# A change to a kernel

A Trainium2 kernel in Tile for eight cores. Each change is traced through the code before it is run; then its result is given, and at the end why.

## The reference

~~~python
import numpy as np
import jax
import jax.numpy as jnp
def _softmax(x, axis=-1):
    return jax.nn.softmax(x, axis=axis)
def _gelu(x):
    return jax.nn.gelu(x, approximate=True)
def _silu(x):
    return jax.nn.silu(x)
def _sigmoid(x):
    return jax.nn.sigmoid(x)
def _layernorm(x, axis=-1, eps=1e-05):
    m = jnp.mean(x, axis=axis, keepdims=True)
    v = jnp.var(x, axis=axis, keepdims=True)
    return (x - m) / jnp.sqrt(v + eps)
def _scatter_add(tgt, idx, src, axis=0):
    return tgt.at[idx].add(src)
def _segment_sum(src, seg, n):
    return jax.ops.segment_sum(src, seg, n)
kernel_name = 'mk_rec_standalone_d1_rec_r8_53cfa7'
def setup_float32(seed: int=0):
    np.random.seed(seed)
    _w = jnp.asarray
    def _rec_inputs():
        import jax
        import jax.numpy as jnp
        _rk = jax.random.key(0)
        r_x = -0.000392918 + 0.999932 * jax.random.normal(jax.random.fold_in(_rk, 1), (2048, 32, 64), jnp.float32)
        return r_x
    r_x = _rec_inputs()
    def _L0_rec_setup():
        import jax, jax.numpy as jnp
        import numpy as np
        BATCH = 1024
        NUM_FIELDS = 32
        EMBED_DIM = 64
        NUM_IX = NUM_FIELDS * (NUM_FIELDS - 1) // 2
        key = jax.random.key(0)
        kx, kk = jax.random.split(key)
        x = jax.random.normal(kx, (BATCH, NUM_FIELDS, EMBED_DIM), dtype=jnp.float32)
        fan = EMBED_DIM + EMBED_DIM
        limit = float(np.sqrt(6.0 / fan))
        kernel = jax.random.uniform(kk, (EMBED_DIM, NUM_IX, EMBED_DIM), dtype=jnp.float32, minval=-limit, maxval=limit)
        return {'x': x, 'kernel': kernel}
    _L0_rec_all = _L0_rec_setup()
    _L0_rec_in = {k: v for k, v in _L0_rec_all.items() if k in ('kernel',)}
    del _L0_rec_all
    return {'r_x': r_x, 'L0_rec_kernel': _L0_rec_in['kernel']}
def reference_float32(r_x, L0_rec_kernel):
    import jax
    import jax.numpy as jnp
    def _L0_rec_ref(x, kernel):
        import jax, jax.numpy as jnp
        import numpy as np
        BATCH = 1024
        NUM_FIELDS = 32
        EMBED_DIM = 64
        NUM_IX = NUM_FIELDS * (NUM_FIELDS - 1) // 2
        num_fields = x.shape[1]
        row, col = np.triu_indices(num_fields, k=1)
        p = x[:, row]
        q = x[:, col]
        out = jnp.einsum('bni,oni,bno->bn', p, kernel, q)
        return out
    y = _L0_rec_ref(r_x, L0_rec_kernel)
    return y
_drawn_inputs = setup_float32
def setup_float32(seed=0):
    import zlib
    import numpy as np
    out = dict(_drawn_inputs(seed))
    spreads = {}
    factors = {}
    for name, (base, spread) in spreads.items():
        noise = np.random.default_rng([zlib.crc32(name.encode()), seed]).standard_normal(out[name].shape)
        drawn = base * np.exp(spread * noise) if base else spread * noise
        out[name] = jnp.asarray(drawn.astype(out[name].dtype))
    for name, factor in factors.items():
        out[name] = (out[name] * factor).astype(out[name].dtype)
    return out
def setup_inputs():
    return {k: jnp.asarray(v).astype(jnp.bfloat16) for k, v in setup_float32(0).items()}
def reference(**inputs):
    out = reference_float32(**{k: v.astype(jnp.float32) for k, v in inputs.items()})
    return jax.tree.map(lambda v: v.astype(jnp.bfloat16), out)
~~~

## The kernel

This version passes the check below.

~~~python
import concourse.bass as bass
import concourse.tile as tile
from concourse import mybir
from concourse.masks import make_identity
from concourse.replica_groups import get_cc_xor_peer_info
F, E, B = 32, 64, 256
NIX = F * (F - 1) // 2
BF = mybir.dt.bfloat16
FP = mybir.dt.float32
MUL = mybir.AluOpType.mult
ET = mybir.EngineType
CHUNKS = [(13, 12, 14, 15, 9, 8, 7, 6), (3, 2, 1, 0), (5, 4), (11, 10)]
XP = ((0, 8), (8, 12), (12, 14), (14, 16))
HEAD = [[(13, 1), (13, 2)], [(12, 2), (12, 3)], [(12, 1), (14, 1)]]
def n0(r):
    return r * (F - 1) - r * (r - 1) // 2
def nof(r, c):
    return n0(r) + c - r - 1
def input_shard_spec():
    return {"r_x": (("core_a", "core_b", "hbm"), None, None)}
class Group:
    def __init__(self, ci):
        self.ci = ci
        self.cells = {}
        self.diag = False
def plan_chunk(ci, ks):
    ds = sorted({k // 2 for k in ks})
    last = ci == len(CHUNKS) - 1
    def group(tiles):
        g = Group(ci)
        for jj, (k, j) in enumerate(tiles):
            for h in range(2):
                g.cells[(h, jj)] = ("p", k, 2 * k + 2 * j + h)
        return g
    head = [[group(t)] for t in HEAD] if ci == 0 else []
    quads, lones, twos, ones = [], [], [], []
    for k in ks[4:] if ci == 0 else ks:
        t = [(k, j) for j in range(1, 16 - k)]
        if ci == 0:
            t.sort(reverse=True)
        while len(t) >= 4:
            quads.append([group(t[0:2]), group(t[2:4])])
            t = t[4:]
        if len(t) >= 2:
            twos.append(t[:2])
            t = t[2:]
        ones += t
        if len(twos) == 2:
            lo, hi = sorted(twos)
            twos = []
            quads.append([group([lo[0], hi[0]]), group([lo[1], hi[1]])])
    lones += [group(t) for t in twos]
    ones.sort(key=lambda t: ks.index(t[0]))
    lones += [group(sorted(ones[i:i + 2])) for i in range(0, len(ones), 2)]
    g = Group(ci)
    g.diag = True
    for i, d in enumerate(ds):
        g.cells[(i // 2, i % 2)] = ("d", d, None)
    lones.insert(0 if last else len(lones), g)
    items = head + quads + [[q] for q in lones]
    groups = [q for it in items for q in it]
    segs, w, col = [], 0, {}
    for d in ds:
        lo, hi = n0(4 * d), n0(4 * d + 4)
        if segs and segs[-1][1] == lo:
            segs[-1] = (segs[-1][0], hi, segs[-1][2])
        else:
            segs.append((lo, hi, w))
        for n in range(lo, hi):
            col[n] = w + n - lo
        w += hi - lo
    return groups, col, w, segs, items
UNITS = """
0 1 3 5 56 62 17 16 18 41+39 21 13 20 46 33 35+31 25+30 34 45 40+38 32 19+22 43 14+15 36 24 44 12+9 37 49 10
57 27+29 47 54+52 58 53+51 42 7+8 6 61 23 63 59+60 64 4 48+50 11 55 26+28 2
"""
ORDER = """
m0 c0 t12 m1 k12 t8 x0 k8 m2 c1 x1 M3 c2 m4 r1 x2 c4 x50 m8 c8 M5 m6 m7 p45 x3 r3 x45 t4 c6 m10 r2 x39 c7 c10
m11 k4 t0 m9 x38 c11 c9 m12 k0 M17 x47 m15 c12 r8 c15 r6 r7 m14 p27 x6 M16 c14 m19 x27 c19 p30 r9 r12 r4 x7
m23 c23 x23 M18 m13 c13 m24 r5 c24 p25 x8 r11 x41 r0 m22 M21 m30 c22 c30 r14 x11 p25 x10 m25 c25 M20 x21 m29
r23 r22 c29 m27 r21 p30 x12 r18 m28 c27 M33 r13 x16 c28 m34 c34 r25 p17 r10 x14 m26 r15 M45 m38 c26 c38 r16
r17 m37 r33 r19 m40 x32 p17 x18 c37 c40 x49 r45 M32 x28 m42 r26 r20 m39 r29 r34 c42 r27 m46 p37 x20 c39 M43 o0
x19 c46 m41 c41 r32 r30 m31 p9 x22 r40 c31 x13 r38 m35 x9 M36 r37 m48 p37 r41 c35 r39 m50 c48 r28 r46 c50 x24
M44 x15 m53 r43 r24 m56 c53 p46 x26 x46 m51 M49 c56 r42 c51 m55 p4 c55 r44 x29 r36 x36 m57 M47 r35 c57 r31 m54
p4 m52 r49 x33 r48 r50 x31 r47 M58 x48 o1 c54 m62 r51 r57 c52 c62 m59 x35 M61 r53 c59 m60 r58 x34 c60 x5 r52
r55 p43 r54 r56 o2 x40 m64 x43 c64 r62 m63 r61 c63 r59 x42 x44 r60 r63 r64 o3
"""
TR = {12: 2, 8: 4, 4: 4, 0: 4}
def schedule():
    units = [[int(g) for g in u.split("+")] for u in UNITS.split()]
    pooled, ops = {}, []
    for w in ORDER.split():
        op, a = w[0], int(w[1:])
        if op in "mM":
            ops.append(("mm1", a, op == "M"))
        elif op == "p":
            ops.append(("pool", a, pooled.get(a, 0)))
            pooled[a] = pooled.get(a, 0) + 1
        elif op == "x":
            ops.append(("mult", a, pooled.get(a, 0)))
        elif op == "o":
            ops += [("mine", a), ("send", a)]
        else:
            name = {"c": "copy", "r": "red", "t": "tr", "k": "xa"}[op]
            ops.append((name, a, TR[a]) if op in "tk" else (name, a))
    return ops, units
def kernel(tc, ins, outs):
    nc = tc.nc
    x, kern = ins["r_x"], ins["L0_rec_kernel"]
    out = outs[0]
    plans = [plan_chunk(ci, c) for ci, c in enumerate(CHUNKS)]
    xf = x[:, :, :].rearrange("(t p) f e -> t p (f e)", p=128)
    kap = kern[:, :, :]
    with tc.sbuf_pool(name="const", bufs=1) as cp, tc.sbuf_pool(name="st1", bufs=8) as st1, tc.sbuf_pool(name="st2", bufs=4) as st2, tc.sbuf_pool(name="pr1", bufs=16) as pr1, tc.sbuf_pool(name="pr2", bufs=8) as pr2, tc.psum_pool(name="sums", bufs=2) as accp, tc.psum_pool(name="mms", bufs=2) as mms, tc.psum_pool(name="mmd", bufs=1) as mmd:
        xa = cp.tile([128, 16, B], BF, name="xa")
        xd = cp.tile([128, 9, B], BF, name="xd")
        zero = cp.tile([128, 512], BF, name="zero")
        both = cp.tile([128, 2], BF, name="both")
        ident = cp.tile([128, 128], BF, name="ident")
        xn = [cp.tile([128, 2, (b - a) * 128], BF, name=f"xn{a}") for a, b in XP]
        make_identity(nc, ident[:])
        nc.vector.memset(zero[:, 0:128], 0.0)
        nc.vector.memset(zero[:, 128:512], 0.0)
        nc.vector.memset(both[:], 0.0)
        nc.vector.memset(both[0:64, 0:1], 1.0)
        nc.vector.memset(both[64:128, 1:2], 1.0)
        kts = {}
        def load_x(i, eng):
            a, b = XP[i]
            eng.dma_start(xn[i][:], xf[:, :, a * 128:b * 128].rearrange("t p f -> p t f"))
        def load_k(klo, khi, eng=nc.sync):
            nlo, nhi = n0(2 * klo), n0(2 * khi + 2)
            kt = cp.tile([128, nhi - nlo, E], BF, name=f"kt{klo}")
            for k in range(klo, khi + 1):
                kts[k] = (kt, nlo)
            src = bass.AP(kap.tensor, kap.offset + nlo * E, [[0, 2], [NIX * E, 64], [1, (nhi - nlo) * E]])
            eng.dma_start(kt[:].rearrange("p n e -> p (n e)"), src)
        def kw(r, c, h):
            kt, nlo = kts[r // 2]
            return kt[h * 64:h * 64 + 64, nof(r, c) - nlo, :]
        load_x(3, nc.sync)
        load_k(13, 15)
        load_x(2, nc.sync)
        load_k(12, 12)
        load_x(1, nc.sync)
        load_k(9, 9)
        load_k(8, 8)
        load_x(0, nc.sync)
        for k in (7, 6, 3):
            load_k(k, k)
        def load_xd(lo):
            a = lo * 8
            nc.sync.dma_start(xd[0:64, a // 2:a // 2 + 4, :], xa[0:64, a:a + 8:2, :])
            nc.sync.dma_start(xd[64:128, a // 2:a // 2 + 4, :], xa[0:64, a + 1:a + 8:2, :])
        mine = [cp.tile([128, 2, p[2]], BF, name=f"mine{ci}") for ci, p in enumerate(plans)]
        every = [cp.tile([128, 8, 2, p[2]], BF, name=f"every{ci}") for ci, p in enumerate(plans)]
        def transposes(k0, nk, pool, nm):
            tp = pool.tile([128, nk, B], BF, name=nm)
            i = [j for j, (a, b) in enumerate(XP) if a <= k0 < b][0]
            for k in range(nk):
                o = (k0 - XP[i][0] + k) * 128
                for t in range(2):
                    nc.tensor.transpose(tp[:, k, t * 128:t * 128 + 128], xn[i][:, t, o:o + 128], ident[:])
            return tp
        groups = [g for p in plans for g in p[0]]
        plan, units = schedule()
        where = {g: (u, i) for u, m in enumerate(units) for i, g in enumerate(m)}
        ng = len(groups)
        sums = {}
        prod, staged, src = {}, {}, {}
        def mm1(gi, direct):
            g = groups[gi]
            pool, nm = (mmd, "tpd") if direct else (mms, "tps")
            tp = pool.tile([128, 2, 2, B], FP, name=nm)
            src[gi] = tp
            for j in range(2):
                for p in range(2):
                    for h in range(2):
                        it = g.cells.get((h, j))
                        if it is None:
                            continue
                        dst = tp[p * 64:p * 64 + 64, h, j, :]
                        if it[0] == "p":
                            _, k, c = it
                            hs = h * 64
                            lhs = kw(2 * k + p, c, h)
                            rhs = xa[hs:hs + 64, c // 2, :]
                        else:
                            kk = 2 * it[1] + p
                            lhs = kw(2 * kk, 2 * kk + 1, 1)
                            rhs = xa[64:128, kk, :]
                        nc.tensor.matmul(dst, lhs, rhs, start=True, stop=True, skip_group_check=True)
        def partner(g):
            if g.diag:
                d = [it[1] for it in g.cells.values()]
                if len(d) == 4:
                    return xd[:, d[0]:d[0] + 6, :].rearrange("p (h j) b -> p h j b", j=3)[:, :, 0:2, :]
                return xd[:, d[0]:d[0] + len(d), :]
            ks = [g.cells[(0, j)][1] for j in range(len(g.cells) // 2)]
            if len(ks) == 1:
                return xa[:, ks[0]:ks[0] + 1, :].to_broadcast([128, 2, B])
            k0, k1 = ks
            ap = xa[:, k0:k0 + 1, :].to_broadcast([128, 2, B]) if k0 == k1 else xa[:, k0:k1 + 1:k1 - k0, :]
            return ap.unsqueeze(1).to_broadcast([128, 2, 2, B])
        def view(g, t, i=0):
            t = t[:, 2 * i:2 * i + 2]
            if g.diag and len(g.cells) < 4:
                return t.rearrange("p h j b -> p (h j) b")[:, 0:len(g.cells), :]
            if len(g.cells) == 2:
                return t[:, :, 0, :]
            return t
        def buf(d, u, pools, nm):
            if u not in d:
                n = len(units[u])
                d[u] = pools[n - 1].tile([128, 2 * n, 2, B], BF, name=f"{nm}{n}")
            return d[u]
        def stage(gi):
            u, i = where[gi]
            nc.scalar.copy(view(groups[gi], buf(staged, u, (st1, st2), "st"), i), view(groups[gi], src[gi]))
        def mult(u, lo, hi=None, eng=nc.vector):
            g = groups[units[u][0]]
            pr = buf(prod, u, (pr1, pr2), "pr")
            st = staged.get(u, src.get(units[u][0]))
            if g.diag or len(g.cells) < 4:
                return eng.tensor_tensor(view(g, pr), view(g, st), partner(g), op=MUL)
            hi = hi or 2 * len(units[u])
            x = partner(g)[:, 0:1]
            if hi - lo > 1:
                x = x.to_broadcast([128, hi - lo, 2, B])
            return eng.tensor_tensor(pr[:, lo:hi], st[:, lo:hi], x, op=MUL)
        def red(gi):
            g = groups[gi]
            ci = g.ci
            _, col, w, _, _ = plans[ci]
            if ci not in sums:
                sums[ci] = accp.tile([128, 2, 256], FP, name="sums")
                nc.tensor.matmul(sums[ci][:, :, 0:w], zero[:, 0:128], zero[:, 0:2 * w].rearrange("p (t n) -> p t n", t=2), start=True, stop=True, skip_group_check=True)
            u, i = where[gi]
            for (h, j), (kind, k, c) in sorted(g.cells.items()):
                r = (2 * k, 2 * k + 1) if kind == "p" else (4 * k, 4 * k + 2)
                a, b = (col[nof(q, c if kind == "p" else q + 1)] for q in r)
                for t in range(2):
                    nc.tensor.matmul(sums[ci][:, t, a:b + 1:b - a], prod[u][:, 2 * i + h, j, t * 128:t * 128 + 128], both[:], start=False, stop=True, skip_group_check=True)
        def send(cc, ci):
            for arm in tc.SwitchCoreId([ET.Pool, ET.SP], n=256):
                rank = arm.logical % 8
                infos = [get_cc_xor_peer_info(arm.logical % 128 ^ rank ^ r, r, node_id_4=arm.node_id_4) for r in range(1, 8)]
                if rank:
                    i = infos[rank - 1]
                    cc.remote_dma(every[ci][:, rank], mine[ci][:], remote_sem=cc.sems[ci], pid=i.peer_pid, routing_id=i.peer_routing_id, dma_engine_mask=i.peer_dma_mask)
                    continue
                for lo, hi, o in plans[ci][3]:
                    nc.sync.dma_start(out[:B, lo:hi].rearrange("(t p) n -> p t n", p=128), mine[ci][:, :, o:o + hi - lo])
                cc.wait_inc(cc.sems[ci], sum(bin(i.peer_dma_mask).count("1") for i in infos), acquire=[every[ci][:]])
                got = every[ci][:, 1:].rearrange("p r t n -> p (r t) n")
                for lo, hi, o in plans[ci][3]:
                    nc.sync.dma_start(out[B:, lo:hi].rearrange("(r p) n -> p r n", p=128), got[:, :, o:o + hi - lo])
        with tc.collective(replica_groups=[list(range(8))], shared_outs=[e[:] for e in every], sems=len(CHUNKS)) as cc:
            cc.wait_entry_barrier(synchronizes=[])
            with tc.manual_schedule(engines={ET.PE, ET.Activation, ET.DVE, ET.SP, ET.Pool}):
                warm = mmd.tile([128, 2, 512], FP, name="tpd")
                def dummies(n):
                    for i in range(n):
                        nc.tensor.matmul(warm[0:64, 0, 0:127], zero[:, 0:64], zero[:, 0:127], start=True, stop=True, skip_group_check=True)
                dummies(17)
                tt = transposes(14, 2, mms, "tps")
                dummies(5)
                nc.vector.tensor_copy(xa[:, 14:16, :], tt[:])
                pend, prev = {}, None
                for op, *a in plan:
                    if op == "mm1":
                        mm1(*a)
                    elif op == "copy":
                        stage(a[0])
                    elif op == "mult":
                        prev = mult(*a)
                    elif op == "pool":
                        ins = mult(a[0], a[1], a[1] + 1, nc.gpsimd)
                        if prev is not None:
                            tc.add_manual_dep(ins.ins, prev.ins.name, mybir.DependencyInfo(mybir.DependencyClass.Sync, mybir.DependencyReason.DATA), reason="shared SBUF port")
                    elif op == "send":
                        send(cc, a[0])
                    elif op == "red":
                        red(a[0])
                    elif op == "tr":
                        pend[("x", a[0])] = transposes(a[0], a[1], mmd, "tpd")
                    elif op == "xa":
                        nc.vector.tensor_copy(xa[:, a[0]:a[0] + a[1], :], pend[("x", a[0])][:])
                        if a[0] == 0:
                            load_xd(1)
                            load_xd(0)
                            for k in (2, 1, 0):
                                load_k(k, k)
                            load_k(4, 5)
                            load_k(10, 11)
                    elif op == "mine":
                        eng = nc.vector.tensor_copy if a[0] == len(CHUNKS) - 1 else nc.scalar.copy
                        eng(mine[a[0]][:], sums[a[0]][:, :, 0:plans[a[0]][2]])
~~~

## The check

Each version is built for the chip and then run in the instruction-level simulator with its race detector on. The run must end, and the outputs must be finite and agree with the reference within bounds. A version can fail by a data race, a semaphore race, a deadlock, NaN or inf, wrong values, a read of memory that it has not written, or a refusal by the build. The simulator fills memory that was never written with NaN and refuses most reads of bytes that still belong to an earlier tile. Tile gives a tile its slot at its first write; tiles of one tag take their slots in the order in which the code first writes them, while other ready work may be reordered; a deadlock over slots is found when the kernel is built.

## Change 1, to the kernel above

~~~diff
--- before.py
+++ after.py
@@ -9,6 +9,8 @@
 FP = mybir.dt.float32
 MUL = mybir.AluOpType.mult
 ET = mybir.EngineType
+WIN = 60
+WIN = 60
 CHUNKS = [(13, 12, 14, 15, 9, 8, 7, 6), (3, 2, 1, 0), (5, 4), (11, 10)]
 XP = ((0, 8), (8, 12), (12, 14), (14, 16))
 HEAD = [[(13, 1), (13, 2)], [(12, 2), (12, 3)], [(12, 1), (14, 1)]]
@@ -71,19 +73,19 @@
         w += hi - lo
     return groups, col, w, segs, items
 UNITS = """
-0 1 3 5 56 62 17 16 18 41+39 21 13 20 46 33 35+31 25+30 34 45 40+38 32 19+22 43 14+15 36 24 44 12+9 37 49 10
-57 27+29 47 54+52 58 53+51 42 7+8 6 61 23 63 59+60 64 4 48+50 11 55 26+28 2
+0 1 3 7 56 62 15 13 18 39+38 22 17 27 46 30 34+35 32 24 45 33 37+41 21+19 43 14+16 42 23 44 10+11 29+25 54 9
+57 31+36 51 52+53 58 49+48 40 8 61 20 63 60+59 64 4 50+47 5+6 12 55 28+26 2
 """
 ORDER = """
-m0 c0 t12 m1 k12 t8 x0 k8 m2 c1 x1 M3 c2 m4 r1 x2 c4 x50 m8 c8 M5 m6 m7 p45 x3 r3 x45 t4 c6 m10 r2 x39 c7 c10
-m11 k4 t0 m9 x38 c11 c9 m12 k0 M17 x47 m15 c12 r8 c15 r6 r7 m14 p27 x6 M16 c14 m19 x27 c19 p30 r9 r12 r4 x7
-m23 c23 x23 M18 m13 c13 m24 r5 c24 p25 x8 r11 x41 r0 m22 M21 m30 c22 c30 r14 x11 p25 x10 m25 c25 M20 x21 m29
-r23 r22 c29 m27 r21 p30 x12 r18 m28 c27 M33 r13 x16 c28 m34 c34 r25 p17 r10 x14 m26 r15 M45 m38 c26 c38 r16
-r17 m37 r33 r19 m40 x32 p17 x18 c37 c40 x49 r45 M32 x28 m42 r26 r20 m39 r29 r34 c42 r27 m46 p37 x20 c39 M43 o0
-x19 c46 m41 c41 r32 r30 m31 p9 x22 r40 c31 x13 r38 m35 x9 M36 r37 m48 p37 r41 c35 r39 m50 c48 r28 r46 c50 x24
-M44 x15 m53 r43 r24 m56 c53 p46 x26 x46 m51 M49 c56 r42 c51 m55 p4 c55 r44 x29 r36 x36 m57 M47 r35 c57 r31 m54
-p4 m52 r49 x33 r48 r50 x31 r47 M58 x48 o1 c54 m62 r51 r57 c52 c62 m59 x35 M61 r53 c59 m60 r58 x34 c60 x5 r52
-r55 p43 r54 r56 o2 x40 m64 x43 c64 r62 m63 r61 c63 r59 x42 x44 r60 r63 r64 o3
+m0 t12 c0 m1 c1 k12 t8 x0 k8 m2 x1 c2 M3 x2 m4 c4 r0 m8 M7 m5 c8 x50 p38 x3 x38 m6 x44 r2 t4 k4 c5 m12 c6 m9
+c12 t0 m11 x46 c9 c11 k0 m10 M15 m14 c10 x47 c14 r3 r4 p27 r6 x6 m16 M13 m20 x27 c16 r10 c20 r12 r1 p30 m19 x7
+M18 c19 m17 m23 r7 x23 p30 x8 r15 x40 c17 m21 M22 c23 r9 m29 c21 r11 r16 m25 x11 p25 r13 c29 x10 x21 M27 c25
+p25 m28 x12 x28 c28 r18 m26 r20 r8 m31 c26 M30 c31 m32 r27 r5 r22 c32 p16 m36 c36 x14 M24 m37 x49 c37 r29 r19
+r14 m40 p16 x17 r30 r26 m45 M33 r32 c40 c45 x32 p37 m41 x19 r24 x18 r17 c41 m38 c38 r28 M43 m46 c46 o0 r31 m39
+m35 r33 r45 c39 x20 r23 c35 p9 x22 r21 m34 x13 M42 r41 x9 p37 c34 m50 c50 r43 r38 x24 x15 m47 r46 r36 c47 M44
+m49 c49 r39 p45 x26 r25 m56 c56 m48 M54 r34 r44 c48 x45 m55 c55 r40 r37 r42 p4 x29 r35 o1 m57 M51 m53 r50 x36
+p4 x33 r54 c57 c53 m52 r49 M58 x31 m62 c52 x48 r48 r57 x35 r56 m60 c62 c60 M61 m59 r55 r47 x34 r58 r52 r53 r51
+x5 m64 c59 m63 o2 r62 c64 p42 x39 r61 x42 r59 c63 x43 x41 r60 r64 r63 o3
 """
 TR = {12: 2, 8: 4, 4: 4, 0: 4}
 def schedule():
@@ -115,15 +117,21 @@
         xa = cp.tile([128, 16, B], BF, name="xa")
         xd = cp.tile([128, 9, B], BF, name="xd")
         zero = cp.tile([128, 512], BF, name="zero")
-        both = cp.tile([128, 2], BF, name="both")
+        pairs = cp.tile([128, 2], BF, name="pairs")
+        spread = {}
         ident = cp.tile([128, 128], BF, name="ident")
         xn = [cp.tile([128, 2, (b - a) * 128], BF, name=f"xn{a}") for a, b in XP]
         make_identity(nc, ident[:])
         nc.vector.memset(zero[:, 0:128], 0.0)
         nc.vector.memset(zero[:, 128:512], 0.0)
-        nc.vector.memset(both[:], 0.0)
-        nc.vector.memset(both[0:64, 0:1], 1.0)
-        nc.vector.memset(both[64:128, 1:2], 1.0)
+        nc.vector.memset(pairs[:], 0.0)
+        nc.vector.memset(pairs[0:64, 0:1], 1.0)
+        nc.vector.memset(pairs[64:128, 1:2], 1.0)
+        for k in (13, 12, 14, 15, 9, 8, 7, 6, 3, 2, 1, 0, 5, 4, 11, 10):
+            spread[k] = cp.tile([128, WIN], BF, name=f"spread{k}")
+            nc.gpsimd.memset(spread[k][:], 0.0)
+            nc.gpsimd.memset(spread[k][0:64, 0:1], 1.0)
+            nc.gpsimd.memset(spread[k][64:128, 30 - 2 * k:31 - 2 * k], 1.0)
         kts = {}
         def load_x(i, eng):
             a, b = XP[i]
@@ -166,7 +174,7 @@
         plan, units = schedule()
         where = {g: (u, i) for u, m in enumerate(units) for i, g in enumerate(m)}
         ng = len(groups)
-        sums = {}
+        sums, emitted = {}, {}
         prod, staged, src = {}, {}, {}
         def mm1(gi, direct):
             g = groups[gi]
@@ -231,16 +239,23 @@
         def red(gi):
             g = groups[gi]
             ci = g.ci
-            _, col, w, _, _ = plans[ci]
+            col = plans[ci][1]
             if ci not in sums:
                 sums[ci] = accp.tile([128, 2, 256], FP, name="sums")
-                nc.tensor.matmul(sums[ci][:, :, 0:w], zero[:, 0:128], zero[:, 0:2 * w].rearrange("p (t n) -> p t n", t=2), start=True, stop=True, skip_group_check=True)
+                nc.tensor.matmul(sums[ci][:], zero[:, 0:128], zero[:].rearrange("p (t n) -> p t n", t=2), start=True, stop=False, skip_group_check=True)
             u, i = where[gi]
-            for (h, j), (kind, k, c) in sorted(g.cells.items()):
-                r = (2 * k, 2 * k + 1) if kind == "p" else (4 * k, 4 * k + 2)
-                a, b = (col[nof(q, c if kind == "p" else q + 1)] for q in r)
+            emitted[ci] = emitted.get(ci, 0) + len(g.cells)
+            done = emitted[ci] == sum(len(q.cells) for q in groups if q.ci == ci)
+            for i2, ((h, j), (kind, k, c)) in enumerate(sorted(g.cells.items())):
+                fin = done and i2 == len(g.cells) - 1
                 for t in range(2):
-                    nc.tensor.matmul(sums[ci][:, t, a:b + 1:b - a], prod[u][:, 2 * i + h, j, t * 128:t * 128 + 128], both[:], start=False, stop=True, skip_group_check=True)
+                    wt = prod[u][:, 2 * i + h, j, t * 128:t * 128 + 128]
+                    if kind == "p":
+                        a = col[nof(2 * k, c)]
+                        nc.tensor.matmul(sums[ci][:, t, a:a + WIN], wt, spread[k][:], start=False, stop=fin, skip_group_check=True)
+                    else:
+                        a, b = col[n0(4 * k)], col[n0(4 * k + 2)]
+                        nc.tensor.matmul(sums[ci][:, t, a:b + 1:b - a], wt, pairs[:], start=False, stop=fin, skip_group_check=True)
         def send(cc, ci):
             for arm in tc.SwitchCoreId([ET.Pool, ET.SP], n=256):
                 rank = arm.logical % 8
~~~

### Trace

1. Hunks in order.
   - `WIN = 60` is added twice.
   - `UNITS` and `ORDER` are replaced, which changes the issue order on PE, ACT, DVE and Pool and the use of tags `tps`, `tpd`, `st1/st2`, `pr1/pr2`, `sums`.
   - `both` becomes `pairs`, and sixteen `spread{k}` tiles [128, 60] are written by `nc.gpsimd.memset`.
   - `emitted` is added.
   - `red` starts with a matmul over the full bank. Pair cells then write a 60-column window, diagonal cells write two columns, and `stop` is set only on the last cell.

2. Constants. The second `WIN` rebinds the same value. `both` was read only in `red`, which now says `pairs`; its three memsets are the old ones under a new name. Nothing dangles.

3. Does the window put row 2k+1 in the right column? `nof(2k+1,c) - nof(2k,c)` = n0(2k+1) - n0(2k) - 1 = (31-2k) - 1 = 30-2k. The memset is at column `30 - 2 * k`: 30 for k=0, 4 for k=13, 0 for k=15 (which has no pair cells). Both rows lie in one d block of four rows, so `col` keeps the difference. The other 58 columns receive product times 0.0, which leaves the fp32 sum unchanged for finite products.

4. Does `a:a + WIN` stay within 256? n0 at 0, 4, 8, ..., 32 is 0, 118, 220, 306, 376, 430, 468, 490, 496, so the chunk widths are 152, 220, 86 and 38. In chunk 1 the worst pair is k=3, c=31: n0(6)=171, a=171+24=195, end 255. Chunk 0 has a at most 151, end at most 211. Nothing reaches the `t=1` half or leaves the bank.

5. Written bits. The starting matmul covers [128, 2, 256] fp32 = 2 KiB, one bank, with a moving operand of 512 columns, the limit. The Trainium skill's PSUM page says a first matmul clears the bits over bank × quadrants and sets them on what it writes; matmuls without it then add. Every window column therefore holds zero with its bit set. Columns beyond w are written too and not copied out. `zero[:]` is fully written by its two memsets.

6. `stop`. `done` holds when the emitted cells equal the chunk's cells, so the last `red` sets `stop` for both t. The same page states that the last flag has no observable effect, and `skip_group_check=True` is kept. Diagonals use `col[n0(4k)]` and `col[n0(4k+2)]`; the old `nof(q, q+1)` is n0(q). Same columns.

7. Who writes `spread[k]` before PE reads it? Three Pool memsets each, traced before the manual schedule. The loop lists all sixteen k. PE reads are ordered behind them by tile tracking. The Pool memsets overlap, but the later ones touch only partitions each core already owns. bf16 at start partitions 0 and 64 is legal SBUF on Pool.

8. Space. const: 22,304 + 63,488 for kt + 1,984 + 15,872; staging and products 98,304; about 201,952 bytes. The spread tiles add 16×128 = 2,048, giving about 204,000 against about 212,800. It fits.

9. Group numbers. Chunk 0: 0–2 head, 3–4 k9, 5–6 k8, 7–8 mixed, 9–12 k7, 13–16 k6, 17 lone, 18 diagonal. Chunk 1: 19–24 k3, 25–30 k2, 31–36 k1, 37–42 k0, 43–44 mixed, 45 lone, 46 diagonal. Chunk 2: 47–50 k5, 51–54 k4, 55–56 mixed, 57, 58. Chunk 3: 59–60 k11, 61–62 k10, 63 diagonal, 64.

10. Do joined units share a partner? `mult` uses only the first group's. 39+38 and 37+41 are k0; 34+35 and 31+36 k1; 29+25 and 28+26 k2; 21+19 k3; 52+53 k4; 49+48 and 50+47 k5; 14+16 k6; 10+11 k7; 5+6 k8; 60+59 k11. All agree. The 51 units hold 0..64 once each.

11. Is every operand ready in `ORDER`? First: `x0` needs xa[13], after `k12`; `x2` is unit 2, group 3, after `k8`; `x47` (group 12) needs xa[7], after `k4`; `M15`, `m20` and `M18` follow `k0`. Middle: `p37` is unit 37, group 40, after `c40`; `x20` follows `c37 c41`; `p9` follows `c38 c39`. End: `p42` follows `c60 c59`; `x41` follows `c63`.

12. Does Pool ever read PSUM? Units 38, 27, 30, 25, 16, 37, 9, 45, 4, 42 hold groups 8, 10+11, 9, 23, 32, 40, 39+38, 50+47, 56, 60+59; all are copied, none is an `M`. Units 30, 25, 16, 37 and 4 get two `p` and no `x`, covering both `h`, so all four cells; `r9`, `r23`, `r32`, `r40`, `r56` come after the second. Direct groups 3, 7, 15, 13, 18, 22, 27, 30, 24, 33, 43, 42, 44, 54, 51, 58, 61 are each alone in their unit.

13. Could a slot cycle form? `tpd` has one slot: each `M` or `t` follows the reader of the previous one (`M15` after `k0`, `M13` after `x6`, `M22` after `x8`, `M43` after `x19`, `M61` after `x35`). `tps` has two: no third `m` comes before a `c` frees one; `m39 m35` follow `c38 c46`, `m64` follows `c62 c60`. `st2`: at most three live against four. `pr2`: the ninth tile (unit 9) comes after `r5` freed unit 46, about five live against eight. `pr1`: the seventeenth (unit 12) comes after `r0`. Each occupant's last reader precedes the reuse in issue order.

14. `sums`, two slots. All of 0–18 are reduced before `o0` (last `r17`), and `r50`, the first of chunk 2, comes after it. The 28 groups 19–46 are done before `o1` (last `r35`), and `r62` comes after it. Chunk 2's twelve end with `r51` before `o2`; chunk 3 ends with `r63` before `o3`. The final copies read complete sums, and concurrent PE writes go to another bank.

15. Weighing. No fault was met. The riskiest new access is the 60-column accumulate at a=195, closed by `sums[ci][:]` in the starting matmul and by 255 ≤ 256. Residual doubt is a builder rule about unfinished accumulation groups, which the lines do not show. The forecast is a pass.

Verdict before the run: it passes the check (chance of passing: 90 in 100).

### Result

The version passed the check.

## Why change 1 passed

A near version gave wrong values:

~~~text
AssertionError: relative error 9.004362e-01 > 2e-2
assert 0.9004362012359214 < 0.02
~~~

From that version to this one:

~~~diff
--- before.py
+++ after.py
@@ -10,4 +10,6 @@
 MUL = mybir.AluOpType.mult
 ET = mybir.EngineType
+WIN = 60
+WIN = 60
 CHUNKS = [(13, 12, 14, 15, 9, 8, 7, 6), (3, 2, 1, 0), (5, 4), (11, 10)]
 XP = ((0, 8), (8, 12), (12, 14), (14, 16))
@@ -127,8 +129,8 @@
         nc.vector.memset(pairs[64:128, 1:2], 1.0)
         for k in (13, 12, 14, 15, 9, 8, 7, 6, 3, 2, 1, 0, 5, 4, 11, 10):
-            spread[k] = cp.tile([128, 63 - 2 * k], BF, name=f"spread{k}")
+            spread[k] = cp.tile([128, WIN], BF, name=f"spread{k}")
             nc.gpsimd.memset(spread[k][:], 0.0)
             nc.gpsimd.memset(spread[k][0:64, 0:1], 1.0)
-            nc.gpsimd.memset(spread[k][64:128, 62 - 2 * k:63 - 2 * k], 1.0)
+            nc.gpsimd.memset(spread[k][64:128, 30 - 2 * k:31 - 2 * k], 1.0)
         kts = {}
         def load_x(i, eng):
@@ -238,8 +240,8 @@
             g = groups[gi]
             ci = g.ci
-            _, col, w, _, _ = plans[ci]
+            col = plans[ci][1]
             if ci not in sums:
                 sums[ci] = accp.tile([128, 2, 256], FP, name="sums")
-                nc.tensor.matmul(sums[ci][:, :, 0:w], zero[:, 0:128], zero[:, 0:2 * w].rearrange("p (t n) -> p t n", t=2), start=True, stop=False, skip_group_check=True)
+                nc.tensor.matmul(sums[ci][:], zero[:, 0:128], zero[:].rearrange("p (t n) -> p t n", t=2), start=True, stop=False, skip_group_check=True)
             u, i = where[gi]
             emitted[ci] = emitted.get(ci, 0) + len(g.cells)
@@ -251,5 +253,5 @@
                     if kind == "p":
                         a = col[nof(2 * k, c)]
-                        nc.tensor.matmul(sums[ci][:, t, a:a + 63 - 2 * k], wt, spread[k][:], start=False, stop=fin, skip_group_check=True)
+                        nc.tensor.matmul(sums[ci][:, t, a:a + WIN], wt, spread[k][:], start=False, stop=fin, skip_group_check=True)
                     else:
                         a, b = col[n0(4 * k)], col[n0(4 * k + 2)]
~~~

The easiest place to break is the marker in `spread[k]`. The code decides it: `nof(2*k+1, c) - nof(2*k, c)` is 30-2k for every c, and one d block holds both rows, so `col` keeps that distance. `nc.gpsimd.memset(spread[k][64:128, 30 - 2 * k:31 - 2 * k], 1.0)` puts the odd row's sum there; the other 58 columns of the window add zero.

The near version set `62 - 2 * k:63 - 2 * k`, 32 columns too far. For k=3, c=31, row 6 is at 195 and row 7 belongs at 219, but its sum went to 251. That is past the 220 columns of chunk 1 and never copied out. Where a + 62-2k stays inside the chunk's columns, the sum lands on another pair's column. Odd rows of pair cells were therefore missing or misplaced. That gives finite wrong values, as the relative error of 9.004362e-01 shows. The message names no column, so the tie is by arithmetic.

The window itself holds: the largest a is 195, so it ends at 255 of 256. The starting matmul covers `sums[ci][:]`. By the Trainium skill's PSUM page, a first matmul clears the bank's bits and sets those it writes, so later matmuls without it add.

The trace in hindsight. The forecast was right. Step 3 decided it with 30-2k, the very number the near version has as 62-2k.

Step 7 is false where it says "the later ones touch only partitions each core already owns". A Pool instruction's cores count from its operand's start partition. The full memset gives partitions 64–79 to core 4; the one starting at 64 gives them to core 0. The wait that separates them is not printed.

The doubt of step 15 about a builder rule on open accumulation groups is settled for this build: it was accepted. The recounts of steps 4, 8, 9, 13 and 14 agree with the code.

To carry over. When a two-column scatter becomes a dense window with a fixed marker, derive the marker's offset from the index function for general k, and check that the widest window stays inside columns the starting matmul wrote or that are never read.
